# A change to a kernel

A Trainium2 kernel in raw Bass. Each change is traced through the code before it is run; then its result is given, and at the end why.

## The inputs

From the reference program:

~~~python
kernel_name = 'mk_flamingo_gated_d1_seqx_r2_5986d2'
~~~

The reference program's inputs, by name, type and shape:

~~~text
x: float32 [4, 1024, 512]
ctx_1024: float32 [4, 1024, 512]
mask_BxS2_bk0: bool [4, 1024]
g_xattn: float32 [1]
g_ffn: float32 [1]
L0_xattn_rms_scale: float32 [512]
L0_xattn_q_w: float32 [4, 512, 128]
L0_xattn_kv_w: float32 [2, 1, 512, 128]
L0_xattn_out_w: float32 [4, 128, 512]
L0_ffn_router_w: float32 [8, 512]
L0_ffn_lora_down: float32 [8, 16, 512]
L0_ffn_lora_up: float32 [8, 512, 16]
~~~

## The kernel

This version passes the check below. Parts that the changes do not touch are left out, as marked.

~~~python
from contextlib import ExitStack
import numpy as np
import concourse.bass as bass
from concourse import mybir
F32 = mybir.dt.float32
F32R = mybir.dt.float32r
U8 = mybir.dt.uint8
I32 = mybir.dt.int32
ALU = mybir.AluOpType
ACT = mybir.ActivationFunctionType
AX = mybir.AxisListType
P = 128
B, S, D = 4, 1024, 512
NH, HD = 4, 128
# ... lines 15 to 17 left out
CH = 512
NC = S // CH
T = CH // P
# ... lines 21 to 23 left out
LN_EPS = 1e-5
RMS_EPS = 1e-6
def rope_tables():
    half = HD // 2
# ... lines 28 to 36 left out
    keys = np.stack([cos[:, :S], sin[:, :S]], 1)
    queries = np.stack([cos[:, S:] * scale, sin[:, S:] * scale], 1)
    return np.ascontiguousarray(queries), np.ascontiguousarray(keys)
def gated_block(nc, x, ctx_in, mask, g_xattn, g_ffn, rms_scale, q_w, kv_w, out_w, router_w,
                lora_down, lora_up, q_table, k_table, out):
    stack = ExitStack()
    with stack:
        def sb(name, shape, dt=F32):
            return stack.enter_context(nc.sbuf_tensor(name, shape, dt))
        def sem(name):
            return stack.enter_context(nc.semaphore(name))
# ... lines 48 to 58 left out
        neg_half = sb("neg_half", [P, T])
# ... lines 60 to 62 left out
        xb = [sb(f"x_{i}", [P, T, D]) for i in range(NC)]
# ... lines 64 to 79 left out
        mv1 = sb("mv1", [P, T, 2])
        var1 = sb("var1", [P, T])
        rs1 = sb("rs1", [P, T])
        nm1 = sb("nm1", [P, T])
# ... lines 84 to 111 left out
        ctx_raw = probs[:, 2048:4096].rearrange("p (t d) -> p t d", t=4)
        mask_row = bias[0:1, :].bitcast(U8)
# ... lines 114 to 120 stand in the diff
            rt_full rt_read rt_neg gate_step rt_exp gate_ok dn_full dn_hi dn_done
            ctx_in_s ktab_in mask_b_in bias_ok ctx_bn ctx_stats ctx_rms ctx_inv ctx_normed tc_full tc_hi tc_done
            k_full k_swapped k_sin k_cos k_sum k_hi k_done v_full v_hi v_done"""
# ... lines 124 to 130 left out
        def hold(eng, name, value):
            eng.wait_ge(s[name], value)
            eng.sem_inc(s["passed"], 1)
        def load_flags(eng, b):
            long_path = eng.value_load(flags[0:1, bass.ds(2 * b, 1)], min_val=0, max_val=1)
            group = eng.value_load(flags[0:1, bass.ds(2 * b + 1, 1)], min_val=0, max_val=NG - 1)
            return long_path, group
        def either(eng, long_path, body):
            with eng.If(long_path == 0):
                body(SHORT)
            with eng.Else():
                body(LONG)
        class SHORT:
            nk = GK // P
            unit = 4
            blocks = 1
            bt = GK // P
            ahead = True
        class LONG:
            nk = S // P
            unit = 1
# ... lines 152 to 173 stand in the diff
                    first = group * GK if path is SHORT else 0
                    sp.dma_start(mask_u8[:, 0:n], mask[bass.ds(b, 1), bass.ds(first, n)].to_broadcast([P, n]))\
                        .then_inc(s["mask_b_in"], 16)
                    n = path.bt * P
                    for k in range(path.blocks):
                        first = group * GK if path is SHORT else k * n
                        if k:
                            sp.wait_ge(s["tc_full"], b * 8 + 4)
                            sp.wait_ge(s["k_sum"], b * 2 + 1)
                        sp.dma_start(ctx_raw[:, 0:path.bt, :],
                                     ctx_in[bass.ds(b, 1), bass.ds(first, n), :]
                                     .rearrange("o (t p) d -> p (o t) d", p=P)).then_inc(s["ctx_in_s"], 16 * (2 // path.blocks))
# ... lines 186 to 192 stand in the diff
                         q_w.rearrange("h (k p) n -> p (h k) n", p=P)).then_inc(s["raw_w"], 16)
            sp.dma_start(raw_kv.rearrange("p c k n -> p (c k) n"),
                         kv_w.rearrange("c o (k p) n -> p (c o k) n", p=P)).then_inc(s["raw_kv_in"], 16)
            sp.dma_start(qtab[:, :, :], q_table).then_inc(s["tab_in"], 16)
# ... lines 197 to 203 stand in the diff
                             lora_up[:, k * P:(k + 1) * P, :].rearrange("e p r -> p e r")).then_inc(s["raw_up_in"], 16)
            sp.wait_ge(s["tx_full"], T)
            sp.dma_start(raw_o, out_w.rearrange("h p n -> p h n")).then_inc(s["raw_w"], 16)
            def store(c):
                sp.wait_ge(s["fin_done"], (c + 1) * T + T)
                sp.dma_start(out_rows.rearrange("(c p) d -> p c d", p=P)[:, bass.ds(c * T, T), :], x2[:, :, :])\
                    .then_inc(s["stored"], 16)
# ... lines 211 to 218 stand in the diff
                    lp_now, _ = load_flags(sp, b)
                    lp_next, g_next = load_flags(sp, b + 1)
                    hold(sp, "k_done", (b + 1) * 2)
                    with sp.If(lp_now == 0):
                        hold(sp, "bias_ok", b + 1)
# ... lines 224 to 230 stand in the diff
        def _(pool):
            pool.dma_start(gates_in[:, 0:1], g_xattn.rearrange("(o n) -> o n", o=1).to_broadcast([P, 1])).then_inc(s["g_in"], 16)
            pool.dma_start(gates_in[:, 1:2], g_ffn.rearrange("(o n) -> o n", o=1).to_broadcast([P, 1])).then_inc(s["g_in"], 16)
            pool.memset(ident[:, :], 0.0).then_inc(s["const_step"], 1)
            pool.memset(neg_half[:, :], -0.5).then_inc(s["const_step"], 1)
# ... lines 236 to 244 left out
                               pattern=[[R, E]], channel_multiplier=-1).then_inc(s["const_step"], 1)
            pool.affine_select(out=lower[:, :, :], in_=lower[:, :, :], compare_op=ALU.is_ge, fill=0.0, base=-1,
# ... lines 247 to 262 stand in the diff
                w = 2 // path.blocks
                t0 = k * path.bt
                at = b * 6 + k * 3
                m, var = mvc[:, t0:t0 + path.bt, 0], mvc[:, t0:t0 + path.bt, 1]
                square, total, inv = (smallc[:, t0:t0 + path.bt, i] for i in range(3))
                pool.wait_ge(s["ctx_stats"], b * 8 + (t0 + path.bt) * path.unit)
                pool.tensor_tensor(square, m, m, ALU.mult).then_inc(s["ctx_rms"], w)
                pool.wait_ge(s["ctx_rms"], at + w)
                pool.tensor_tensor(total, square, var, ALU.add).then_inc(s["ctx_rms"], w)
                hold(pool, "ctx_rms", at + 2 * w)
                pool.tensor_scalar(total, total, RMS_EPS, 1.0, ALU.add, ALU.mult).then_inc(s["ctx_rms"], w)
                pool.wait_ge(s["ctx_rms"], at + 3 * w)
                pool.tensor_tensor(inv, total, neg_half[:, 0:path.bt], ALU.pow).then_inc(s["ctx_inv"], w)
                hold(pool, "ctx_inv", b * 2 + (k + 1) * w)
                for j in range(path.bt):
                    pool.tensor_scalar(ctx_raw[:, j, :], ctx_raw[:, j, :], smallc[:, t0 + j, 2:3], 1.0,
                                       ALU.mult, ALU.mult).then_inc(s["ctx_normed"], path.unit)
            def k_sines(b, path, k):
                n = path.bt * P
                w = 2 // path.blocks
                pool.wait_ge(s["k_swapped"], b * 4 + (k + 1) * w * 2)
                pool.wait_ge(s["ktab_in"], 16 * (b * 2 + (k + 1) * w))
                pool.tensor_tensor(q_sin[:, 0:n], q_swap[:, 0:n], ktab[:, 1, 0:n], ALU.mult).then_inc(s["k_sin"], w)
            def q_sine(c, cc, h):
                pool.wait_ge(s["q_swapped"], (c * NH + h + 1) * 2)
                _, swapped, sines, _ = rotation(h)
                pool.tensor_tensor(sines, swapped, qtab[:, 1, cc * CH:(cc + 1) * CH], ALU.mult)\
                    .then_inc(s["q_sin_ok"], 1)
            def ln2(c, t):
                m = small2[:, t, :]
                at = (c * T + t) * 3
                hold(pool, "ln2_stats", c * T + t + 1)
                pool.tensor_scalar(m[:, 0:1], mv2[:, t, 1:2], LN_EPS, 1.0, ALU.add, ALU.mult).then_inc(s["ln2_var"], 1)
                pool.wait_ge(s["ln2_var"], at + 1)
                pool.tensor_tensor(m[:, 1:2], m[:, 0:1], neg_half[:, 0:1], ALU.pow).then_inc(s["ln2_var"], 1)
                hold(pool, "ln2_var", at + 2)
                pool.tensor_scalar(m[:, 2:3], mv2[:, t, 0:1], -1.0, m[:, 1:2], ALU.mult, ALU.mult).then_inc(s["ln2_var"], 1)
                pool.tensor_scalar(m[:, 3:4], m[:, 1:2], t12[:, 1:2], 1.0, ALU.mult, ALU.add).then_inc(s["ln2_scales"], 1)
                hold(pool, "ln2_var", at + 3)
                pool.tensor_scalar(m[:, 4:5], m[:, 2:3], t12[:, 1:2], 1.0, ALU.mult, ALU.mult).then_inc(s["ln2_scales"], 1)
            def affine(c, t):
                hold(pool, "y_ready", c * T + t + 1)
                pool.tensor_scalar(x2[:, t, :], x2[:, t, :], small2[:, t, 3:4], small2[:, t, 4:5],
                                   ALU.mult, ALU.add).then_inc(s["aff_ready"], 1)
# ... lines 307 to 314 stand in the diff
                lp, _ = load_flags(pool, 0)
                def first_keys(path):
                    for k in range(path.blocks):
# ... lines 318 to 358 stand in the diff
            act.activation(t12[:, :], gates_in[:, :], ACT.Tanh).then_inc(s["tanh_ok"], 1)
            def hi(dst, src, wait, at, done, inc=1):
                act.wait_ge(s[wait], at)
                act.activation(dst, src, ACT.Copy).then_inc(s[done], inc)
            def tx_hi(n, tiles=range(T)):
                for t in tiles:
                    hi(xT[0][:, :, t * P:(t + 1) * P], tbank[t % 2][:, :].rearrange("p (k n) -> p k n", k=KC),
                       "tx_full", n * T + t + 1, "tx_hi")
            def ty_hi(c, tiles=range(T)):
                for t in tiles:
                    hi(xT[0][:, :, t * P:(t + 1) * P], tbank[t % 2][:, :].rearrange("p (k n) -> p k n", k=KC),
                       "ty_full", c * T + t + 1, "ty_hi")
            def q_swap_halves(n, h):
                act.wait_ge(s["q_full"], n * NH + h + 1)
                proj, swapped, _, _ = rotation(h)
                act.activation(swapped[0:64, :], proj[64:128, :], ACT.Copy).then_inc(s["q_swapped"], 1)
                act.activation(swapped[64:128, :], proj[0:64, :], ACT.Copy).then_inc(s["q_swapped"], 1)
            def q_high(n, h):
                act.wait_ge(s["q_sum"], n * NH + h + 1)
                act.activation(qT[0][:, h, :], rotation(h)[3], ACT.Copy).then_inc(s["q_hi"], 1)
            def exps(path, c, h):
                w = path.nk * P
                o = (h % 2) * 1024 if path.ahead else 0
                for qt in range(T):
                    i = h * T + qt
                    act.wait_ge(s["lg_min"], c * 16 + i + 1)
                    p = probs[:, o + qt * w:o + (qt + 1) * w]
                    act.activation(p, p, ACT.Exp, bias=lmin[:, i:i + 1], scale=-1.0,
                                   accum_out=lsum[:, i:i + 1]).then_inc(s["ex_done"], 1)
# ... lines 388 to 392 left out
            def y(c, t):
                act.wait_ge(s["ln2_scales"], (c * T + t) * 2 + 2)
                act.activation(norm[:, t, :], x2[:, t, :], ACT.Identity, bias=small2[:, t, 2:3],
                               scale=small2[:, t, 1:2]).then_inc(s["y_ready"], 1)
            def ctx_high(b, path, k):
                for j in range(path.bt):
                    kt = k * path.bt + j
                    hi(ctx_part(0, path)[:, :, j * P:(j + 1) * P], tbank[kt % 2][:, :].rearrange("p (k n) -> p k n", k=KC),
                       "tc_full", b * 8 + (kt + 1) * path.unit, "tc_hi", path.unit)
            def k_swap_halves(b, path, k):
                w = 2 // path.blocks
                n = path.bt * P
                act.wait_ge(s["k_full"], b * 2 + (k + 1) * w)
                act.activation(q_swap[0:64, 0:n], qbank[64:128, 0:n], ACT.Copy).then_inc(s["k_swapped"], w)
                act.activation(q_swap[64:128, 0:n], qbank[0:64, 0:n], ACT.Copy).then_inc(s["k_swapped"], w)
            def k_high(b, path, k):
                w = 2 // path.blocks
                n = path.bt * P
                at = b * 2 + (k + 1) * w
                act.wait_ge(s["k_sum"], at)
                act.activation(kT[0][:, k * n:(k + 1) * n], q_rot[:, 0:n], ACT.Copy).then_inc(s["k_hi"], w)
            def v_high(b, path, k):
                w = 2 // path.blocks
                n = path.bt * P
                hi(v[0][:, k * path.bt:(k + 1) * path.bt, :], enc[:, 0:n].rearrange("p (t n) -> p t n", n=HD),
                   "v_full", b * 2 + (k + 1) * w, "v_hi", w)
            def prologue():
# ... lines 420 to 433 left out
                lp, _ = load_flags(act, 0)
# ... lines 435 to 453 left out
            def attention(path, b, cc, first, last):
# ... lines 455 to 459 left out
                def weighted(h):
                    if not path.ahead:
                        for kt in range(path.nk):
                            tp_high(path, c, h, kt)
                    pv_high(c, h)
                    if not path.ahead and h < NH - 1:
                        exps(path, c, h + 1)
                def turned(h):
                    if path.ahead:
                        for kt in range(path.nk):
                            tp_high(path, c, h, kt)
# ... lines 471 to 479 stand in the diff
                turned(1)
# ... lines 481 to 484 left out
                if not last:
                    tx_hi(n)
                weighted(1)
                turned(2)
                exps_ahead(3)
                for h in (0, 1):
                    if h:
                        turned(3)
                    if not last:
# ... lines 494 to 539 stand in the diff
        def _(dve):
            dve.sem_inc(s["fin_done"], T)
# ... lines 542 to 553 stand in the diff
                for t in range(T):
                    lo(xT[1][:, :, t * P:(t + 1) * P], tbank[t % 2][:, :].rearrange("p (k n) -> p k n", k=KC),
                       xT[0][:, :, t * P:(t + 1) * P], "tx_hi", n * T + t + 1, "tx_done")
            def ty_lo(c, tiles=range(T)):
                for t in tiles:
                    lo(xT[1][:, :, t * P:(t + 1) * P], tbank[t % 2][:, :].rearrange("p (k n) -> p k n", k=KC),
                       xT[0][:, :, t * P:(t + 1) * P], "ty_hi", c * T + t + 1, "ty_done")
            def q_cos(n, ncc, h):
                i = n * NH + h
                if not (isinstance(i, int) and i == 0):
                    dve.wait_ge(s["q_done"], i)
                dve.wait_ge(s["q_swapped"], (i + 1) * 2)
                proj, _, _, rotated = rotation(h)
                dve.tensor_tensor(rotated, proj, qtab[:, 0, ncc * CH:(ncc + 1) * CH], ALU.mult)\
                    .then_inc(s["q_cos_ok"], 1)
            def q_sum(n, h):
                i = n * NH + h
                dve.wait_ge(s["q_cos_ok"], i + 1)
                dve.wait_ge(s["q_sin_ok"], i + 1)
                _, _, sines, rotated = rotation(h)
                dve.tensor_tensor(rotated, rotated, sines, ALU.add).then_inc(s["q_sum"], 1)
            def q_low(n, h):
                i = n * NH + h
                dve.wait_ge(s["q_hi"], i + 1)
                dve.tensor_tensor(qT[1][:, h, :], rotation(h)[3], qT[0][:, h, :].bitcast(F32), ALU.subtract)\
                    .then_inc(s["q_done"], 1)
            def minima(path, c, h):
                w = path.nk * P
                o = (h % 2) * 1024 if path.ahead else 0
                for qt in range(T):
# ... lines 584 to 586 left out
                    dve.tensor_tensor_reduce(probs[:, o + qt * w:o + (qt + 1) * w], src, bias[:, 0:w], 1.0, 3.4e38,
                                             ALU.add, ALU.min, lmin[:, i:i + 1]).then_inc(s["lg_min"], 1)
            def normalize(path, c, h):
# ... lines 590 to 594 left out
                for qt in range(T):
                    p = probs[:, o + qt * w:o + (qt + 1) * w]
                    dve.tensor_scalar(p, p, lrec[:, h * T + qt:h * T + qt + 1], None, ALU.mult).then_inc(s["nrm_done"], 1)
# ... lines 598 to 603 left out
            def residual(c, cc, t, first):
# ... lines 605 to 607 left out
                dve.tensor_tensor(x2[:, t, :], tp[t % 2][:, :], xb[cc][:, t, :], ALU.add)\
                    .then_inc(s["res_done"], 1)
            def ln2_stats(c, t):
                dve.wait_ge(s["res_done"], c * T + t + 1)
# ... lines 612 to 614 left out
            def ctx_stats(b, path, k):
                w = 2 // path.blocks
                dve.wait_ge(s["ctx_in_s"], 16 * (b * 2 + (k + 1) * w))
                for j in range(path.bt):
                    kt = k * path.bt + j
                    dve.bn_stats(st6[:, 2, j, :], ctx_raw[:, j, :]).then_inc(s["ctx_bn"], path.unit)
                    hold(dve, "ctx_bn", b * 8 + (kt + 1) * path.unit)
                    dve.bn_aggr(mvc[:, kt, :], st6[:, 2, j, :]).then_inc(s["ctx_stats"], path.unit)
            def mask_bias(b, path):
                m = path.nk * P
                dve.wait_ge(s["mask_b_in"], (b + 1) * 16)
                dve.tensor_scalar(bias[:, 0:m], mask_u8[:, 0:m], -FILL, FILL, ALU.mult, ALU.add)\
                    .then_inc(s["bias_ok"], 1)
            def ctx_low(b, path, k):
                for j in range(path.bt):
                    kt = k * path.bt + j
                    lo(ctx_part(1, path)[:, :, j * P:(j + 1) * P], tbank[kt % 2][:, :].rearrange("p (k n) -> p k n", k=KC),
                       ctx_part(0, path)[:, :, j * P:(j + 1) * P], "tc_hi", b * 8 + (kt + 1) * path.unit, "tc_done", path.unit)
            def k_cos(b, path, k, rotations):
                w = 2 // path.blocks
                n = path.bt * P
                at = b * 2 + (k + 1) * w
                if k:
                    dve.wait_ge(s["k_done"], at - w)
                dve.wait_ge(s["q_done"], rotations)
                dve.wait_ge(s["k_swapped"], at * 2)
                dve.wait_ge(s["ktab_in"], 16 * at)
                dve.tensor_tensor(q_rot[:, 0:n], qbank[:, 0:n], ktab[:, 0, 0:n], ALU.mult).then_inc(s["k_cos"], w)
            def k_low(b, path, k):
                w = 2 // path.blocks
                n = path.bt * P
                at = b * 2 + (k + 1) * w
                dve.wait_ge(s["k_cos"], at)
                dve.wait_ge(s["k_sin"], at)
                dve.tensor_tensor(q_rot[:, 0:n], q_rot[:, 0:n], q_sin[:, 0:n], ALU.add).then_inc(s["k_sum"], w)
                dve.wait_ge(s["k_hi"], at)
                dve.tensor_tensor(kT[1][:, k * n:(k + 1) * n], q_rot[:, 0:n],
                                  kT[0][:, k * n:(k + 1) * n].bitcast(F32), ALU.subtract).then_inc(s["k_done"], w)
            def v_low(b, path, k):
                w = 2 // path.blocks
                n = path.bt * P
                lo(v[1][:, k * path.bt:(k + 1) * path.bt, :], enc[:, 0:n].rearrange("p (t n) -> p t n", n=HD),
                   v[0][:, k * path.bt:(k + 1) * path.bt, :], "v_hi", b * 2 + (k + 1) * w, "v_done", w)
            def router(b):
# ... lines 659 to 669 left out
                dve.tensor_scalar(rt[:, 2, 0:1], rt[:, 1, 0:1], -1.0, None, ALU.mult).then_inc(s["rt_neg"], 1)
# ... lines 671 to 685 left out
                dve.scalar_tensor_tensor(out=gate[:, 0:1], in0=rt[:, 7, 1:2], scalar=rt[:, 7, 2:3],
                                         in1=t12[:, 1:2], op0=ALU.mult, op1=ALU.mult).then_inc(s["gate_ok"], 1)
            def down_low(gates, c):
                dve.wait_ge(s["gate_ok"], gates)
                dve.wait_ge(s["dn_hi"], c + 1)
                dve.scalar_tensor_tensor(out=dT[1][:, :], in0=tbank[1][:, :], scalar=gate[:, 0:1], in1=dT[0][:, :].bitcast(F32),
                                         op0=ALU.mult, op1=ALU.subtract).then_inc(s["dn_done"], 1)
# ... lines 693 to 697 left out
            def split_scaled(raw, dst, high, scale, wait, at, done):
                dve.wait_ge(s[wait], at)
                dve.scalar_tensor_tensor(out=dst, in0=raw, scalar=scale, in1=high.bitcast(F32),
                                         op0=ALU.mult, op1=ALU.subtract).then_inc(s[done], 1)
            def path_flags():
# ... lines 703 to 709 left out
                link(dve.tensor_reduce(f[:, 0], mask_row.rearrange("o (b g k) -> o b g k", b=B, g=NG), AX.X, ALU.max))
                for g in range(NG):
                    link(dve.tensor_scalar(f[:, 1, :, g], f[:, 0, :, g], float(g), None, ALU.mult))
                link(dve.tensor_reduce(f[:, 2, :, 0], f[:, 0], AX.X, ALU.add))
                link(dve.tensor_reduce(f[:, 2, :, 1], f[:, 1], AX.X, ALU.add))
                link(dve.tensor_scalar(f[:, 2, :, 2], f[:, 2, :, 1], float(NG - 1), None, ALU.min))
                o = flags[:, :].rearrange("o (b a) -> o b a", a=2)
                link(dve.tensor_scalar(o[:, :, 0], f[:, 2, :, 0], 1.0, None, ALU.not_equal))
# ... lines 718 to 724 stand in the diff
                dve.tensor_copy(wrt[0][:, :, :], aux).then_inc(s["rt_ok"], 1)
# ... lines 726 to 741 left out
                lp, _ = load_flags(dve, 0)
# ... lines 743 to 758 left out
            def attention(path, b, cc, first, last):
                c = b * NC + cc
                n = c + 1
                ncc = 1 - cc
                def turned(h):
                    if path.ahead:
                        for kt in range(path.nk):
                            tp_low(path, c, h, kt)
# ... lines 767 to 769 left out
                def normalize_ahead(h):
                    if path.ahead:
                        normalize(path, c, h)
                def weighted(h):
                    if not path.ahead:
                        for kt in range(path.nk):
                            tp_low(path, c, h, kt)
                    pv_low(c, h)
# ... lines 778 to 791 stand in the diff
                    router(b)
                turned(1)
# ... lines 794 to 806 left out
                if not last:
                    q_cos(n, ncc, 0)
# ... lines 809 to 858 stand in the diff
                residual_stats(2)
# ... lines 860 to 878 stand in the diff
                final(B * NC - 1, t)
        @block.tensor
        def _(pe):
# ... lines 882 to 894 left out
            def tx(n, waits):
                for t in range(T):
                    if t < 2:
                        waits(t)
                    else:
                        pe.wait_ge(s["tx_done"], n * T + t - 1)
                    pe.wait_ge(s["xn_ready"], n * T + t + 1)
                    turn_norm(t, "tx_full")
            def ty(c):
                for t in range(T):
                    if t < 2:
                        pe.wait_ge(s["fin_done"], c * T + T)
                    else:
                        pe.wait_ge(s["ty_done"], c * T + t - 1)
                    pe.wait_ge(s["y_ready"], c * T + t + 1)
                    turn_norm(t, "ty_full")
            def router(b, c):
                pe.wait_ge(s["ty_done"], c * T + 3)
                product(tbank[0][:, 0:E], lambda p, k: xT[p][:, k, 0:1].to_broadcast([P, P]),
                        lambda q, k: wrt[q][:, k, :], KC).then_inc(s["rt_full"], 1)
            def down(c):
                pe.wait_ge(s["ty_done"], (c + 1) * T)
                product(tbank[1][:, :], lambda p, k: wdn[p][:, k, :], lambda q, k: xT[q][:, k, :], KC)\
                    .then_inc(s["dn_full"], 1)
            def up(c, tiles=range(T)):
                for t in tiles:
# ... lines 921 to 924 left out
                    product(tbank[t % 2][:, :], lambda p, _: dT[p][:, t * P:(t + 1) * P],
                            lambda q, _: wup[q][:, :], 1).then_inc(s["up_full"], 1)
            def q_proj(n, h):
                pe.wait_ge(s["tx_done"], (n + 1) * T)
# ... lines 929 to 957 left out
            def turn_probs(path, c, h, kt, first):
                w = path.nk * P
                o = (h % 2) * 1024 if path.ahead else 0
                at = (c * NH + h) * 8
                if path.ahead and h:
                    pe.wait_ge(s["tp_done"], at - 4 + 4 * kt)
                elif not path.ahead and kt >= 2:
                    pe.wait_ge(s["tp_done"], at + kt - 1)
                elif not path.ahead and h:
                    pe.wait_ge(s["tp_done"], at)
                elif not first:
                    pe.wait_ge(s["res_done"], c * T)
# ... lines 970 to 984 left out
            def attention(path, b, cc, first, last):
                c = b * NC + cc
                n = c + 1
                def others(h):
# ... lines 989 to 1002 left out
                    if h == 2:
                        if not first:
                            if not last:
                                pe.wait_ge(s["tx_done"], (n + 1) * T)
# ... lines 1007 to 1031 left out
            def out_proj(c, t):
                if t < 2:
                    pe.wait_ge(s["wo_ok"], NH)
                    pe.wait_ge(s["tp_done"], (c + 1) * NH * 8)
                    pe.wait_ge(s["pv_done"], (c + 1) * NH)
                else:
                    pe.wait_ge(s["res_done"], c * T + t - 1)
                product(tp[t % 2][:, :], lambda p, h: eT[p][:, h, t * P:(t + 1) * P],
                        lambda q, h: wo[q][:, h, :], NH).then_inc(s["op_full"], 1)
            def turn_ctx(b, path, k):
                for j in range(path.bt):
                    kt = k * path.bt + j
                    pe.wait_ge(s["ctx_normed"], b * 8 + (kt + 1) * path.unit)
                    if kt >= 2:
                        pe.wait_ge(s["tc_done"], b * 8 + (kt - 1) * path.unit)
                    for kk in range(KC):
                        last = turn(tbank[kt % 2][:, kk * P:(kk + 1) * P], ctx_raw[:, j, kk * P:(kk + 1) * P])
                    last.then_inc(s["tc_full"], path.unit)
            def k_proj(b, path, k, rotations):
# ... lines 1051 to 1053 left out
                if k:
                    pe.wait_ge(s["k_cos"], b * 2 + k)
# ... lines 1056 to 1059 left out
            def v_proj(b, path, k):
                w = 2 // path.blocks
                if k:
                    pe.wait_ge(s["v_done"], b * 2 + k)
                for j in range(path.bt):
                    last = product(enc[:, j * P:(j + 1) * P], lambda p, kk: ctx_part(p, path)[:, kk, j * P:(j + 1) * P],
                                   lambda q, kk: wkv[q][:, 1, kk, :], KC)
                last.then_inc(s["v_full"], w)
            def keys_there(b):
# ... lines 1069 to 1110 stand in the diff
                pe.transpose(tbank[0][:, k * E:(k + 1) * E], raw_router[:, k * P:(k + 1) * P], ident[0:E, 0:E])
            pe.transpose(tbank[1][:, 0:KC], raw_rms, ident[0:KC, 0:KC]).then_inc(s["aux_full"], 1)
# ... lines 1113 to 1120 left out
            lp, _ = load_flags(pe, 0)
# ... lines 1122 to 1134 left out
            for k in range(KC):
                last = turn(tbank[1][:, k * P:(k + 1) * P], raw_up[:, k, :])
# ... lines 1137 to 1143 stand in the diff
_INS = ["x", "ctx_1024", "mask_BxS2_bk0", "g_xattn", "g_ffn", "L0_xattn_rms_scale", "L0_xattn_q_w",
        "L0_xattn_kv_w", "L0_xattn_out_w", "L0_ffn_router_w", "L0_ffn_lora_down", "L0_ffn_lora_up"]
_OUT = ((B, S, D), "float32")
# ... lines 1147 to 1166 left out
~~~

## The check

Each version is built for the chip and then run in the instruction-level simulator with its race detector on. The run must end, and the outputs must be finite and agree with the reference within bounds. A version can fail by a data race, a semaphore race, a deadlock, NaN or inf, wrong values, a read of memory that it has not written, or a refusal by the build. The simulator fills memory that was never written with NaN and refuses most reads of bytes that still belong to an earlier tile.

## Change 1, to the kernel above

~~~diff
--- before.py
+++ after.py
@@ -114,7 +114,7 @@
         names = """passed g_in raw_w raw_kv_in raw_dn_in raw_up_in raw_aux_in tab_in mask_in ident_ok const_ok tanh_ok
             aux_full rms_ok rt_ok dn_w_full dn_w_hi dn_w_ok up_w_full up_w_hi up_w_ok wq_hi wq_ok wo_hi wo_ok
             wkv_hi wkv_ok flags_ok flag_step const_step
-            x_in0 x_in1 ln1_bn ln1_stats ln1_scales xn_ready tx_full tx_hi tx_done ty_full ty_hi ty_done
+            x_in0a x_in0b x_in1a x_in1b ln1_bn ln1_stats ln1_scales xn_ready tx_full tx_hi tx_done ty_full ty_hi ty_done
             q_full q_swapped q_sin_ok q_cos_ok q_sum q_hi q_done
             lg_full lg_min ex_done rec_done nrm_done tp_full tp_hi tp_done pv_full pv_hi pv_done
             op_full res_done ln2_bn ln2_stats ln2_var ln2_scales y_ready aff_ready up_full fin_done stored
@@ -152,22 +152,37 @@
             blocks = 2
             bt = 4
             ahead = False
-        def pipeline(eng, step):
-            step(0, 0, first=True)
+        def pipeline(eng, attention, outputs):
+            lp, _ = load_flags(eng, 0)
+            def first_chunk(path):
+                attention(path, 0, 0, True, False)
+                outputs(path, 0, 0, False, True, False)
+            either(eng, lp, first_chunk)
             with eng.Fori(0, B - 1) as b:
-                step(b, 1)
-                step(b + 1, 0)
-            step(B - 1, 1, last=True)
+                lp, _ = load_flags(eng, b)
+                either(eng, lp, lambda path: attention(path, b, 1, False, False))
+                lp, _ = load_flags(eng, b + 1)
+                def next_batch(path):
+                    outputs(path, b, 1, True, False, False)
+                    attention(path, b + 1, 0, False, False)
+                    outputs(path, b + 1, 0, False, False, False)
+                either(eng, lp, next_batch)
+            lp, _ = load_flags(eng, B - 1)
+            def last_chunk(path):
+                attention(path, B - 1, 1, False, True)
+                outputs(path, B - 1, 1, False, False, True)
+            either(eng, lp, last_chunk)
         @block.sync
         def _(sp):
-            def rows(t, b, cc):
-                start = (b * NC + cc) * T
-                return t.rearrange("(c p) d -> p c d", p=P)[:, bass.ds(start, T), :]
+            def rows(t, b, cc, first, n):
+                start = (b * NC + cc) * T + first
+                return t.rearrange("(c p) d -> p c d", p=P)[:, bass.ds(start, n), :]
             x_rows = x.rearrange("b s d -> (b s) d")
             out_rows = out.rearrange("b s d -> (b s) d")
-            x_in = [s["x_in0"], s["x_in1"]]
-            def load_x(b, cc):
-                sp.dma_start(xb[cc][:, :, :], rows(x_rows, b, cc)).then_inc(x_in[cc], 16)
+            x_in = [[s[f"x_in{cc}{half}"] for half in "ab"] for cc in range(NC)]
+            def load_x(b, cc, half):
+                tiles = slice(half * T // 2, (half + 1) * T // 2)
+                sp.dma_start(xb[cc][:, tiles, :], rows(x_rows, b, cc, half * T // 2, T // 2)).then_inc(x_in[cc][half], 16)
             def load_ctx(b, long_path, group):
                 def body(path):
                     n = path.nk * P
@@ -186,7 +201,8 @@
                         sp.dma_start(ktab[:, :, 0:n], k_table[:, :, bass.ds(first, n)]).then_inc(s["ktab_in"], 16 * (2 // path.blocks))
                 either(sp, long_path, body)
             sp.dma_start(mask_row, mask.rearrange("b s -> (b s)").rearrange("(o n) -> o n", o=1)).then_inc(s["mask_in"], 16)
-            load_x(0, 0)
+            load_x(0, 0, 0)
+            load_x(0, 0, 1)
             sp.dma_start(raw_router, router_w).then_inc(s["raw_aux_in"], 16)
             sp.dma_start(raw_rms, rms_scale.rearrange("(k p) -> k p", p=P)).then_inc(s["raw_aux_in"], 16)
             sp.dma_start(raw_q.rearrange("p h k n -> p (h k) n"),
@@ -197,7 +213,8 @@
             sp.wait_ge(s["flags_ok"], 1)
             lp, g = load_flags(sp, 0)
             load_ctx(0, lp, g)
-            load_x(0, 1)
+            load_x(0, 1, 0)
+            load_x(0, 1, 1)
             sp.dma_start(raw_dn, lora_down.rearrange("e r d -> (e r) d")).then_inc(s["raw_dn_in"], 16)
             for k in range(KC):
                 sp.dma_start(raw_up[:, k, :].rearrange("p (e r) -> p e r", e=E),
@@ -211,8 +228,9 @@
             def step(b, cc, first=False, last=False):
                 c = b * NC + cc
                 if not (first or last):
-                    sp.wait_ge(s["res_done"], c * T)
-                    load_x(b + cc, 1 - cc)
+                    for half in (0, 1):
+                        sp.wait_ge(s["res_done"], (c - 1) * T + (half + 1) * T // 2)
+                        load_x(b + cc, 1 - cc, half)
                 if not first:
                     store(c - 1)
                 if cc == NC - 1 and not last:
@@ -224,7 +242,11 @@
                     with sp.Else():
                         hold(sp, "tp_full", (c + 1) * NH * 8)
                     load_ctx(b + 1, lp_next, g_next)
-            pipeline(sp, step)
+            step(0, 0, first=True)
+            with sp.Fori(0, B - 1) as b:
+                step(b, 1)
+                step(b + 1, 0)
+            step(B - 1, 1, last=True)
             store(B * NC - 1)
             sp.wait_ge(s["stored"], 16 * B * NC)
         @block.gpsimd
@@ -247,16 +269,20 @@
                                pattern=[[1, E], [-1, E]], channel_multiplier=0).then_inc(s["const_step"], 1)
             pool.wait_ge(s["const_step"], 7)
             pool.drain().then_inc(s["const_ok"], 1)
-            def ln1(c):
-                hold(pool, "ln1_stats", (c + 1) * T)
-                pool.tensor_scalar(var1[:, :], mv1[:, :, 1], 1.0 + RMS_EPS, LN_EPS * RMS_EPS, ALU.mult, ALU.add)\
+            def ln1(c, half):
+                two = slice(half * T // 2, (half + 1) * T // 2)
+                at = c * 6 + half * 3
+                hold(pool, "ln1_stats", c * T + (half + 1) * T // 2)
+                pool.tensor_scalar(var1[:, two], mv1[:, two, 1], 1.0 + RMS_EPS, LN_EPS * RMS_EPS, ALU.mult, ALU.add)\
                     .then_inc(s["ln1_scales"], 1)
-                pool.tensor_scalar(nm1[:, :], mv1[:, :, 0], -1.0, 0.0, ALU.mult, ALU.add).then_inc(s["ln1_scales"], 1)
-                pool.wait_ge(s["ln1_scales"], c * 3 + 2)
-                pool.tensor_tensor(rs1[:, :], var1[:, :], neg_half[:, :], ALU.pow).then_inc(s["ln1_scales"], 1)
-            def xn(c, cc):
-                hold(pool, "ln1_scales", c * 3 + 3)
-                for t in range(T):
+                pool.tensor_scalar(nm1[:, two], mv1[:, two, 0], -1.0, 0.0, ALU.mult, ALU.add).then_inc(s["ln1_scales"], 1)
+                pool.wait_ge(s["ln1_scales"], at + 2)
+                pool.tensor_tensor(rs1[:, two], var1[:, two], neg_half[:, two], ALU.pow).then_inc(s["ln1_scales"], 1)
+            def xn(c, cc, half, reuse):
+                hold(pool, "ln1_scales", c * 6 + half * 3 + 3)
+                for t in range(half * T // 2, (half + 1) * T // 2):
+                    if reuse:
+                        hold(pool, "ty_full", (c - 2) * T + t + 1)
                     pool.tensor_scalar(norm[:, t, :], xb[cc][:, t, :], nm1[:, t:t + 1], rs1[:, t:t + 1],
                                        ALU.add, ALU.mult).then_inc(s["xn_ready"], 1)
             def ctx_norm(b, path, k):
@@ -307,8 +333,9 @@
             def prologue():
                 pool.wait_ge(s["tanh_ok"], 1)
                 pool.wait_ge(s["tab_in"], 16)
-                ln1(0)
-                xn(0, 0)
+                for half in (0, 1):
+                    ln1(0, half)
+                    xn(0, 0, half, False)
                 for h in range(NH):
                     q_sine(0, 0, h)
                 pool.wait_ge(s["flags_ok"], 1)
@@ -318,41 +345,41 @@
                         ctx_norm(0, path, k)
                         k_sines(0, path, k)
                 either(pool, lp, first_keys)
-            def step(b, cc, first=False, last=False):
+            def attention(path, b, cc, first, last):
                 c = b * NC + cc
-                if not last:
-                    ln1(c + 1)
-                    if first:
-                        pool.wait_ge(s["wo_ok"], NH)
-                    else:
-                        pool.wait_ge(s["ty_full"], c * T)
-                    xn(c + 1, 1 - cc)
+                if first:
+                    pool.wait_ge(s["wo_ok"], NH)
+                if not last:
+                    ln1(c + 1, 0)
+                    xn(c + 1, 1 - cc, 0, not first)
+                if not first:
+                    affine(c - 1, T - 1)
+                if not last:
+                    ln1(c + 1, 1)
+                    xn(c + 1, 1 - cc, 1, not first)
                     q_sine(c + 1, 1 - cc, 0)
                     q_sine(c + 1, 1 - cc, 1)
-                if cc == NC - 1 and not last:
-                    lp, _ = load_flags(pool, b + 1)
-                    either(pool, lp, lambda path: outputs(c, 1 - cc, b + 1, path, last))
-                else:
-                    outputs(c, 1 - cc, None, None, last)
-            def outputs(c, ncc, new_batch, path, last):
-                if path:
-                    ctx_norm(new_batch, path, 0)
+            def outputs(path, b, cc, new_keys, first, last):
+                c, ncc = b * NC + cc, 1 - cc
+                if new_keys:
+                    ctx_norm(b + 1, path, 0)
                 if not last:
                     q_sine(c + 1, ncc, 2)
                 ln2(c, 0)
-                if path:
-                    k_sines(new_batch, path, 0)
                 if not last:
                     q_sine(c + 1, ncc, 3)
-                if path and path.blocks == 2:
-                    ctx_norm(new_batch, path, 1)
-                    k_sines(new_batch, path, 1)
+                if new_keys:
+                    k_sines(b + 1, path, 0)
+                    if path.blocks == 2:
+                        ctx_norm(b + 1, path, 1)
+                        k_sines(b + 1, path, 1)
                 for t in range(1, T):
                     ln2(c, t)
-                for t in range(T):
+                for t in range(T - 1):
                     affine(c, t)
             prologue()
-            pipeline(pool, step)
+            pipeline(pool, attention, outputs)
+            affine(B * NC - 1, T - 1)
         @block.scalar
         def _(act):
             act.wait_ge(s["g_in"], 32)
@@ -471,9 +498,11 @@
                 turned(0)
                 if not first:
                     ty_hi(c - 1, (0, 1))
+                    y(c - 1, T - 1)
+                    ty_hi(c - 1, (2,))
                 exps_ahead(1)
                 if not first:
-                    ty_hi(c - 1, (2, 3))
+                    ty_hi(c - 1, (3,))
                 weighted(0)
                 if cc and not first:
                     router_exp(b)
@@ -494,46 +523,33 @@
                         q_swap_halves(n, h)
                         q_high(n, h)
                     weighted(2 + h)
-            def outputs(c, new_batch, path, last):
-                keys = path.blocks if new_batch is not None else 0
+            def outputs(path, b, cc, new_keys, first, last):
+                c = b * NC + cc
                 if not last:
                     q_swap_halves(c + 1, 2)
                     q_high(c + 1, 2)
-                if keys:
-                    ctx_high(new_batch, path, 0)
-                    k_swap_halves(new_batch, path, 0)
+                    q_swap_halves(c + 1, 3)
+                if new_keys:
+                    ctx_high(b + 1, path, 0)
                 y(c, 0)
-                if keys:
-                    k_high(new_batch, path, 0)
-                if not last:
-                    q_swap_halves(c + 1, 3)
-                if keys:
-                    v_high(new_batch, path, 0)
                 if not last:
                     q_high(c + 1, 3)
-                if keys == 2:
-                    ctx_high(new_batch, path, 1)
-                    k_swap_halves(new_batch, path, 1)
-                    k_high(new_batch, path, 1)
-                    v_high(new_batch, path, 1)
+                if new_keys:
+                    k_swap_halves(b + 1, path, 0)
+                    k_high(b + 1, path, 0)
+                    v_high(b + 1, path, 0)
+                    if path.blocks == 2:
+                        ctx_high(b + 1, path, 1)
+                        k_swap_halves(b + 1, path, 1)
+                        k_high(b + 1, path, 1)
+                        v_high(b + 1, path, 1)
+                if not last:
+                    exps(path, c + 1, 0)
                 y(c, 1)
-                if not last:
-                    exps(path, c + 1, 0)
                 y(c, 2)
-                y(c, 3)
-            def step(b, cc, first=False, last=False):
-                c = b * NC + cc
-                lp, _ = load_flags(act, b)
-                def same_batch(path):
-                    attention(path, b, cc, first, last)
-                    if cc == 0 or last:
-                        outputs(c, None, path, last)
-                either(act, lp, same_batch)
-                if cc and not last:
-                    lp2, _ = load_flags(act, b + 1)
-                    either(act, lp2, lambda path: outputs(c, b + 1, path, last))
             prologue()
-            pipeline(act, step)
+            pipeline(act, attention, outputs)
+            y(B * NC - 1, T - 1)
             ty_hi(B * NC - 1)
             down_high(B * NC - 1)
         @block.vector
@@ -542,12 +558,13 @@
             def lo(dst, src, high, wait, at, done, inc=1):
                 dve.wait_ge(s[wait], at)
                 dve.tensor_tensor(dst, src, high.bitcast(F32), ALU.subtract).then_inc(s[done], inc)
-            def ln1(b, cc):
+            def ln1(b, cc, half):
                 c = b * NC + cc
-                dve.wait_ge(s[f"x_in{cc}"], b * 16 + 16)
-                for t in range(T):
+                tiles = range(half * T // 2, (half + 1) * T // 2)
+                dve.wait_ge(s[f"x_in{cc}{'ab'[half]}"], b * 16 + 16)
+                for t in tiles:
                     dve.bn_stats(st6[:, 0, t, :], xb[cc][:, t, :]).then_inc(s["ln1_bn"], 1)
-                for t in range(T):
+                for t in tiles:
                     hold(dve, "ln1_bn", c * T + t + 1)
                     dve.bn_aggr(mv1[:, t, :], st6[:, 0, t, :]).then_inc(s["ln1_stats"], 1)
             def tx_lo(n):
@@ -718,7 +735,8 @@
                 dve.tensor_copy(o[:, :, 1], f[:, 2, :, 2]).then_inc(s["flags_ok"], 1)
             def prologue():
                 path_flags()
-                ln1(0, 0)
+                ln1(0, 0, 0)
+                ln1(0, 0, 1)
                 dve.wait_ge(s["aux_full"], 1)
                 aux = tbank[0][:, 0:KC * E].rearrange("p (k n) -> p k n", k=KC)
                 dve.tensor_scalar(rms1[:, :], tbank[1][:, 0:KC], 1.0, None, ALU.add).then_inc(s["rms_ok"], 1)
@@ -778,14 +796,18 @@
                     if not path.ahead and h < NH - 1:
                         minima(path, c, h + 1)
                         normalize(path, c, h + 1)
+                if not last:
+                    ln1(b + cc, ncc, 0)
                 turned(0)
                 if not first:
                     ty_lo(c - 1, (0, 1))
                 minima_ahead(1)
-                if not last:
-                    ln1(b + cc, ncc)
                 if not first:
-                    ty_lo(c - 1, (2, 3))
+                    ty_lo(c - 1, (2,))
+                if not last:
+                    ln1(b + cc, ncc, 1)
+                if not first:
+                    ty_lo(c - 1, (3,))
                 normalize_ahead(1)
                 weighted(0)
                 if cc:
@@ -809,50 +831,54 @@
                 if not first:
                     final(c - 1, 2)
                     final(c - 1, 3)
-                if not last:
-                    q_sum(n, 0)
-                    q_low(n, 0)
-                weighted(2)
-                turned(3)
-                if not last:
-                    q_cos(n, ncc, 1)
-                    q_sum(n, 1)
-                    q_low(n, 1)
-                weighted(3)
-            def outputs(c, cc, new_batch, path, first, last):
-                n = c + 1
-                keys = path.blocks if new_batch is not None else 0
+                for h in (0, 1):
+                    if h:
+                        turned(3)
+                        if not last:
+                            q_cos(n, ncc, 1)
+                    if path.ahead:
+                        if not last and h == 0:
+                            q_sum(n, 0)
+                        weighted(2 + h)
+                        if not last and h == 1:
+                            q_sum(n, 1)
+                    elif not last:
+                        q_sum(n, h)
+                    if not last:
+                        q_low(n, h)
+                    if not path.ahead:
+                        weighted(2 + h)
+            def outputs(path, b, cc, new_keys, first, last):
+                c, n = b * NC + cc, b * NC + cc + 1
                 def residual_stats(t):
                     residual(c, cc, t, first)
                     ln2_stats(c, t)
-                if keys:
-                    ctx_stats(new_batch, path, 0)
-                    mask_bias(new_batch, path)
+                if new_keys:
+                    ctx_stats(b + 1, path, 0)
                 if not last:
                     q_cos(n, 1 - cc, 2)
+                if new_keys:
+                    mask_bias(b + 1, path)
+                residual_stats(0)
+                if not last:
                     q_sum(n, 2)
-                residual_stats(0)
-                if not last:
                     q_low(n, 2)
-                if keys:
-                    ctx_low(new_batch, path, 0)
-                    k_cos(new_batch, path, 0, n * NH + 3)
-                    k_low(new_batch, path, 0)
-                if not last:
-                    if keys:
-                        dve.wait_ge(s["k_done"], new_batch * 2 + 2 // keys)
                     q_cos(n, 1 - cc, 3)
+                if new_keys:
+                    ctx_low(b + 1, path, 0)
+                if not last:
                     q_sum(n, 3)
-                if keys:
-                    v_low(new_batch, path, 0)
-                if not last:
                     q_low(n, 3)
-                if keys == 2:
-                    ctx_stats(new_batch, path, 1)
-                    ctx_low(new_batch, path, 1)
-                    k_cos(new_batch, path, 1, (n + 1) * NH)
-                    k_low(new_batch, path, 1)
-                    v_low(new_batch, path, 1)
+                if new_keys:
+                    k_cos(b + 1, path, 0, (n + 1) * NH)
+                    k_low(b + 1, path, 0)
+                    v_low(b + 1, path, 0)
+                    if path.blocks == 2:
+                        ctx_stats(b + 1, path, 1)
+                        ctx_low(b + 1, path, 1)
+                        k_cos(b + 1, path, 1, (n + 1) * NH)
+                        k_low(b + 1, path, 1)
+                        v_low(b + 1, path, 1)
                 residual_stats(1)
                 if not last:
                     minima(path, n, 0)
@@ -860,19 +886,8 @@
                 if not last:
                     normalize(path, n, 0)
                 residual_stats(3)
-            def step(b, cc, first=False, last=False):
-                c = b * NC + cc
-                lp, _ = load_flags(dve, b)
-                def same_batch(path):
-                    attention(path, b, cc, first, last)
-                    if cc == 0 or last:
-                        outputs(c, cc, None, path, first, last)
-                either(dve, lp, same_batch)
-                if cc and not last:
-                    lp2, _ = load_flags(dve, b + 1)
-                    either(dve, lp2, lambda path: outputs(c, cc, b + 1, path, first, last))
             prologue()
-            pipeline(dve, step)
+            pipeline(dve, attention, outputs)
             ty_lo(B * NC - 1)
             down_low(B, B * NC - 1)
             for t in range(T):
@@ -1069,42 +1084,26 @@
                 pe.wait_ge(s["k_done"], (b + 1) * 2)
                 pe.wait_ge(s["v_done"], (b + 1) * 2)
                 pe.wait_ge(s["bias_ok"], b + 1)
-            def outputs(c, new_batch, path, last):
-                n = c + 1
-                keys = path.blocks if new_batch is not None else 0
+            def outputs(path, b, cc, new_keys, first, last):
+                c, n = b * NC + cc, b * NC + cc + 1
                 if not last:
                     q_proj(n, 2)
                 out_proj(c, 0)
-                if keys:
+                if not last:
+                    q_proj(n, 3)
+                if new_keys:
                     pe.wait_ge(s["fin_done"], n * T)
-                    turn_ctx(new_batch, path, 0)
-                    k_proj(new_batch, path, 0, n * NH + 2)
-                if not last:
-                    q_proj(n, 3)
-                if keys:
-                    v_proj(new_batch, path, 0)
-                if keys == 2:
-                    turn_ctx(new_batch, path, 1)
-                    k_proj(new_batch, path, 1, None)
-                    v_proj(new_batch, path, 1)
+                    for k in range(path.blocks):
+                        turn_ctx(b + 1, path, k)
+                        k_proj(b + 1, path, k, n * NH + 2)
+                        v_proj(b + 1, path, k)
                 out_proj(c, 1)
-                if keys:
-                    keys_there(new_batch)
+                if new_keys:
+                    keys_there(b + 1)
                 if not last:
                     first_logits(path, n)
                 out_proj(c, 2)
                 out_proj(c, 3)
-            def step(b, cc, first=False, last=False):
-                c = b * NC + cc
-                lp, _ = load_flags(pe, b)
-                def same_batch(path):
-                    attention(path, b, cc, first, last)
-                    if cc == 0 or last:
-                        outputs(c, None, path, last)
-                either(pe, lp, same_batch)
-                if cc and not last:
-                    lp2, _ = load_flags(pe, b + 1)
-                    either(pe, lp2, lambda path: outputs(c, b + 1, path, last))
             pe.wait_ge(s["ident_ok"], 1)
             pe.wait_ge(s["raw_aux_in"], 32)
             for k in range(KC):
@@ -1137,7 +1136,7 @@
             last.then_inc(s["up_w_full"], 1)
             pe.wait_ge(s["dn_w_ok"], 1)
             pe.wait_ge(s["up_w_ok"], 1)
-            pipeline(pe, step)
+            pipeline(pe, attention, outputs)
             ty(B * NC - 1)
             down(B * NC - 1)
             up(B * NC - 1)
~~~

### Trace

1. The diff, hunk by hunk.
 - Names: `x_in0`/`x_in1` become four semaphores, `x_in0a` to `x_in1b`.
 - `pipeline`: now calls `attention` and `outputs` inside `either`. `next_batch` joins the outputs of chunk (b,1) to the attention of (b+1,0).
 - sync: `load_x` moves two tiles of `xb[cc]` per DMA, and its wait on `res_done` is split in two.
 - gpsimd: `ln1` and `xn` work by half (`var1`, `nm1`, `rs1`, `norm`), with six `ln1_scales` counts per chunk. `affine(c, 3)` moves into the next attention, and `outputs` is reordered.
 - scalar: `y(c-1, 3)` moves between `ty_hi` tiles. `outputs` is reordered and `exps` is placed before `y(c, 1)`.
 - vector: `ln1` by half, with `ty_lo` split. The `q_sum`/`q_low`/`weighted` tail of attention becomes a loop over h, and `outputs` is reordered.
 - tensor: `q_proj(n, 3)` now precedes `turn_ctx`, `k_proj` and `v_proj`.

2. x loads. With T = 4, `slice(half * T // 2, ...)` gives 0:2 and 2:4. In step c the waits are `res_done` at (c-1)*4+2 and (c-1)*4+4. Residuals of chunk c-1 read `xb[1-cc]`, the buffer being refilled, so tiles 0 and 1 are free at +2 and tiles 2 and 3 at +4. Each half semaphore gets 16 per batch, and `b * 16 + 16` matches: the prologue supplies 16, and batch 1 waits for 32. One DMA per semaphore is in flight, which agrees with the Trainium skill's page "DMA: Bandwidth & Descriptors", where only the full count means all the data has landed. This closes.

3. `ln1_scales`. Chunk 0 half 0: at = 0, a wait for 2, then `xn` holds for 3. Half 1: at = 3, a wait for 5, a hold for 6. Chunk 1 starts at 6. Each half makes three increments, so the counts agree. `ln1_stats` is held at c*4+2 and c*4+4, which matches two `bn_aggr` per half.

4. Is `norm` overwritten too early? `xn(c + 1, ..., not first)` holds `ty_full` at (c-1)*4+t+1 for each tile, and that is the turn of y(c-1, t), the last reader of the slot. For the first chunk there is no such hold, but `wo_ok` comes first. `raw_o` is loaded only after `tx_full` reaches T, so `wo_ok` follows the first reads of `norm`. This closes.

5. The deferred tile 3. Scalar does `ty_hi(c - 1, (0, 1))`, `y(c - 1, 3)`, then `ty_hi` of tile 2. PE `ty` tile 2 needs `ty_done` of tile 0, and tile 3 needs `y_ready` of 4. Vector does `ty_lo(0, 1)` before `minima_ahead(1)`. Pool waits for `y_ready` of 4 in `affine(c-1, 3)`, and `ln2(c-1, 3)` was issued in the earlier outputs. No cycle appears here. The tails after the pipeline add the last `y` and `affine`, so chunk 7 is covered.

6. The new key order. Does `k_proj` overwrite a query projection still being read, now that `q_proj(n, 3)` precedes it and the argument is still `n * NH + 2`? Vector issues `q_cos(n, 1 - cc, 3)` before `ctx_low`, and `q_cos` waits for `q_swapped`, so scalar's reads come before it too. The printed waits of `k_proj` are left out, but it multiplies `ctx_part`, whose low half is written by `ctx_low`, so a correct wait on that also orders the query reads. Scalar's `k_swap_halves` follows `q_high(c + 1, 3)`, which waits for head 3's `q_sum`, hence for `q_sin`. `k_cos` waits for all of `q_done`. Nothing fails on the printed lines.

7. For LONG blocks, scalar's `ctx_high` of block 1 follows `v_high` of block 0, which waits for `v_full`, so PE has finished with `ctx_part` by then. Sync's second block load waits for `tc_full` and `k_sum`, both supplied by block 0. This closes.

8. The vector tail of attention, SHORT path (`ahead = True`), not last. The new order is:
 - h = 0: `q_sum(n, 0)`, `weighted(2)`, `q_low(n, 0)`.
 - h = 1: `turned(3)`, `q_cos(n, ncc, 1)`, `weighted(3)`, then `q_sum(n, 1)`, `q_low(n, 1)`.
 The old order had `q_sum(n, 1)` and `q_low(n, 1)` before `weighted(3)`. Can scalar supply what `weighted(3)` needs before `q_sum(n, 1)` has been issued?

9. Scalar's matching loop is unchanged: for h = 1 it runs `turned(3)`, then under `if not last:` `q_swap_halves(n, h)` and `q_high(n, h)`, and only then `weighted(2 + h)`. `q_high` begins with `act.wait_ge(s["q_sum"], n * NH + h + 1)`. In the first chunk c = 0, n = 1, h = 1, the wait is for `q_sum` at 6. Scalar's `weighted(3)` on the SHORT path is just `pv_high(c, 3)`, issued after that wait.

10. Vector's `weighted(3)` on the SHORT path is `pv_low(c, 3)`. Its body is left out, but every printed `lo` waits for its high half, and the names `pv_full pv_hi pv_done` form the same triple. The low half of `eT` needs the high half as subtrahend, so it waits for the `pv_hi` of head 3. Counts in chunk 0: `q_sum` has 4 from the prologue and 1 from head 0, making 5. Vector stops for `pv_hi` of head 3. Scalar stops for `q_sum` at 6, which stands behind vector's stopped instruction. Each needs the other's later instruction.

11. Does h = 0 suffer likewise? There `q_sum(n, 0)` precedes `weighted(2)` on vector, so scalar's `q_high(n, 0)` passes and `pv_high(c, 2)` follows. That part closes. On the LONG path `q_sum(n, h)` and `q_low(n, h)` both precede `weighted(2 + h)`, so it closes as well. Could the queues overtake? The Trainium skill's PSUM page gives the scalar and vector queues as strict FIFO, so neither later instruction can slip forward.

12. Is SHORT taken? `flags` are set by `not_equal` to 1 over the count of groups present, so a batch whose mask lies in one group is SHORT. The mask values are not printed. The kernel is built around that case, and one SHORT batch suffices, since attention on (b, 0) is never last.

13. Weighing: the x loads, the halves and the key order close, while the crossing of `q_high(n, 1)` and `pv_low(c, 3)` stops two in-order queues on every schedule once a SHORT batch is met. What remains uncertain is the unprinted body of `pv_low` and the mask. The forecast is a hang in the first SHORT attention.

Verdict before the run: it deadlocks (chance of passing: 9 in 100).

### Result

The version deadlocked.

~~~text
DeadlockException: Deadlock detected!
simulate(): machine quiescent with 43 timeline(s) still parked — deadlock:
  core 0 I-11984: parked on SemWait { wait: SyncWait { sync_type: semaphore, id: 163, ant_name: Some("s_res_done"), wait_mode: sem_ge_reg, wait_value: None, wait_reg: Some("SP_tmp_119") }, receive_overhead_ns: 0 }
  core 0 I-1866: parked on SemWait { wait: SyncWait { sync_type: semaphore, id: 148, ant_name: Some("s_q_sum"), wait_mode: sem_ge_imm, wait_value: Some(6), wait_reg: None }, receive_overhead_ns: 8 }
  core 0 I-3866: parked on SemWait { wait: SyncWait { sync_type: semaphore, id: 160, ant_name: Some("s_pv_hi"), wait_mode: sem_ge_imm, wait_value: Some(4), wait_reg: None }, receive_overhead_ns: 7 }
[cut]
~~~

## Trying a fix

Steps 8 to 10 found this: `s_q_sum` at 6 is scalar's `q_high(1, 1)`, and `s_pv_hi` at 4 is vector's `pv_low(0, 3)`. A repair must issue `q_sum(n, 1)` before SHORT `weighted(3)`; vector is where the order changed.

~~~diff
--- before.py
+++ after.py
@@ -838,9 +838,7 @@
                             q_cos(n, ncc, 1)
                     if path.ahead:
-                        if not last and h == 0:
-                            q_sum(n, 0)
+                        if not last:
+                            q_sum(n, h)
                         weighted(2 + h)
-                        if not last and h == 1:
-                            q_sum(n, 1)
                     elif not last:
                         q_sum(n, h)
~~~

Vector now supplies the sixth `q_sum` before it waits for `pv_hi` at 4, so scalar passes `q_high(1, 1)` and reaches `pv_high(0, 3)`. Each count keeps its number of increments, and head 0 already ran in this order. The risk is that `q_low(n, 1)` still follows `weighted(3)`, where a left-out tensor wait could need `q_done` sooner. A later race or deadlock in the reordered `outputs`, hidden so far by this stop, is the larger risk. Chance of passing: 77 in 100.

The patched version passed the check.

The pass confirms that the cycle is gone and that the reordered `outputs` run on the paths that the drawn masks take; the patched version was not run on a chip. The patch cures the fault and gives up only the delay of `q_sum(n, 1)` behind `weighted(3)`. "A repair must issue `q_sum(n, 1)` before SHORT `weighted(3)`" is too strong: scalar could run SHORT `weighted(2 + h)` ahead of `q_high(n, h)` instead, which by the printed lines also breaks this cycle. No run tested the other hunks alone.

## Why change 1 failed

The deciding rule is in-order issue: the Trainium skill's PSUM page calls the ScalarE and VectorE queues strict FIFO. Two such queues stop for good when each waits for an increment that the other issues later.

Before the change, vector ran `q_sum(n, 1)` and `q_low(n, 1)` ahead of `weighted(3)`, the order of scalar's loop. A chip would hang too, though that is not run.

The trace in hindsight. Steps 8 to 10 decided it. Step 10 rested on the left-out body of `pv_low`; the wait on `s_pv_hi` in the message settles that. Step 12 could not see the mask; the immediate wait values fit chunk 0, and only the short path puts `pv_low(0, 3)` ahead of the sixth `q_sum`, so batch 0 took the short path. Step 6 leaned on the unprinted waits of `k_proj`. The failing run stopped before that point and does not test it, but the patched version passes with the same key order in the simulator.

To carry over. When a change reorders one engine's calls, lay each partner engine's order beside it per path and per head. For each wait, check that its producer does not stand behind an instruction waiting, directly or through other engines, on the waiter's own later work.
